# A change to a kernel

A Trainium2 kernel in raw Bass. Each change is traced through the code before it is run; then its result is given, and at the end why.

## The inputs

The reference program's inputs, by name, type and shape:

~~~text
x: float32 [2, 1024, 256]
ctx_1024: float32 [2, 77, 256]
mask_Bx1xSxS2_bk1: bool [2, 1, 1024, 77]
mask_Bx1xSxS2_ik1: int32 [2, 1, 1024, 77]
mask_BxSxS2_ik1: int32 [2, 1024, 77]
mask_BxS2_bf1: bool [2, 77]
L0_xattn_Wq: float32 [256, 256]
L0_xattn_bq: float32 [256]
L0_xattn_Wk: float32 [256, 256]
L0_xattn_bk: float32 [256]
L0_xattn_Wv: float32 [256, 256]
L0_xattn_bv: float32 [256]
L0_xattn_Wo: float32 [256, 256]
L0_xattn_bo: float32 [256]
L0_ffn_gate_w: float32 [8, 256]
L0_ffn_gate_b: float32 [8]
L0_ffn_expert_w: float32 [8, 256, 256]
L0_ffn_expert_b: float32 [8, 256]
L1_xattn_wq: float32 [256, 256]
L1_xattn_wk: float32 [256, 256]
L1_xattn_wv: float32 [256, 256]
L1_xattn_wo: float32 [256, 256]
L1_xattn_bo: float32 [256]
L1_ffn_rhs: float32 [256, 256]
L2_xattn_gamma: float32 [256]
L2_xattn_beta: float32 [256]
L2_ffn_gate_weight: float32 [8, 256]
L2_ffn_e_score_correction_bias: float32 [8]
L2_ffn_gate_proj: float32 [8, 128, 256]
L2_ffn_up_proj: float32 [8, 128, 256]
L2_ffn_down_proj: float32 [8, 256, 128]
L3_xattn_Wq: float32 [256, 1024]
L3_xattn_Wk: float32 [256, 256]
L3_xattn_Wv: float32 [256, 256]
L3_xattn_Wo: float32 [1024, 256]
L3_xattn_rel_pos_bias: float32 [16, 768]
L3_ffn_router_w: float32 [256, 8]
L3_ffn_router_b: float32 [8]
L3_ffn_w1: float32 [8, 256, 1024]
L3_ffn_b1: float32 [8, 1024]
L3_ffn_w2: float32 [8, 1024, 256]
L3_ffn_b2: float32 [8, 256]
L3_ffn_ow1: float32 [256, 1024]
L3_ffn_ob1: float32 [1024]
L3_ffn_ow2: float32 [1024, 256]
L3_ffn_ob2: float32 [256]
~~~

## The kernel

This version passes the check below. Parts that the changes do not touch are left out, as marked.

~~~python
from contextlib import ExitStack
import numpy as np
import concourse.bass as bass
from concourse import mybir
P = 128
ALU = mybir.AluOpType
ACT = mybir.ActivationFunctionType
F32 = mybir.dt.float32
BF16 = mybir.dt.bfloat16
I32 = mybir.dt.int32
U32 = mybir.dt.uint32
U8 = mybir.dt.uint8
AX = mybir.AxisListType.X
ds = bass.ds
B, S, D = 2, 1024, 256
T = B * S
NT = T // P
XW = 260
# ... lines 19 to 21 left out
RW = 32
HALF = NT // 2
PAD = 4
KC = D // P
SK = 77
H = 16
HD = D // H
HPB = 6
ROWS = 32
GROUPS = P // ROWS
# ... lines 32 to 34 left out
NEG = -float(2 ** 100)
EPS = 1e-5
NBLK = -(-H * SK // P)
VHEADS = 2 * HPR
# ... lines 39 to 49 left out
def wait(eng, sem, value):
    if not is_static(value) or value > 0:
        eng.wait_ge(sem, value)
def pipeline(eng, step, first, lo, hi, last, turn=2):
    for t in range(first, lo):
        step(t, t % 2)
    with eng.Fori(0, (hi - lo) // turn) as j:
        for u in range(turn):
            step(j * turn + (lo + u), (lo + u) % 2)
    for t in range(hi, last):
        step(t, t % 2)
# ... lines 61 to 71 left out
def sb(c, name, shape, dt=F32):
    return c.stage_ctx.enter_context(c.nc.sbuf_tensor(name, shape, dt))
# ... lines 74 to 76 left out
def run_stage(c, stage, last=False):
# ... lines 78 to 83 left out
def xt(c, i):
    return c.x[:, ds(i * XW, D)]
def mean_of(c, i):
    return c.mean[:, ds(i, 1)]
def rstd_of(c, i):
    return c.rstd[:, ds(i, 1)]
def bst_of(c, i):
    return c.bst[:, ds(i * 6, 6)]
def dve_variance(c, chain, ve_ready, bst=None):
    nv = c.nc.vector
# ... lines 94 to 98 left out
    chain(nv.scalar_tensor_tensor(out=c.ve[:, :], in0=c.ve[:, :], scalar=0.25, in1=c.ve[:, :],
                                  op0=ALU.mult, op1=ALU.mult))
    chain(nv.scalar_tensor_tensor(out=c.ve[:, :], in0=c.rstd[:, :], scalar=1.0 / D, in1=c.ve[:, :],
                                  op0=ALU.mult, op1=ALU.add))
    nv.tensor_scalar(c.ve[:, :], c.ve[:, :], EPS, None, ALU.add).then_inc(ve_ready, 1)
def dve_rstd(c, dve, chain, ve_ready, std_ready, bst=None):
    dve_variance(c, chain, ve_ready, bst)
    dve.wait_ge(std_ready, 1 if bst is None else 2)
# ... lines 107 to 110 left out
def load_stage(c, d):
# ... lines 112 to 121 left out
    with nc.Block() as block:
# ... lines 123 to 135 left out
        def _(act):
            act.dma_start(c.ident[:, :], d["c_ident"]).then_inc(ident_in, 16)
# ... lines 138 to 143 left out
            act.wait_ge(c.mask_in, 16)
# ... lines 145 to 151 left out
        def _(dve):
# ... lines 153 to 162 left out
            nv.tensor_copy(c.identb[:, :], c.ident[:, :]).then_inc(identb_ok, 1)
# ... lines 164 to 197 left out
        def _(pe):
# ... lines 199 to 205 left out
            for m in range(KC):
                last = nt.matmul(c.ps[5][:, m * P:(m + 1) * P], rsw[:, m, :], c.ident[:, :], start=True, stop=True)
# ... lines 208 to 211 left out
            last.then_inc(cx_ps, 1)
def sp_attn16_inputs(c, sp, d, w):
    for k, name in enumerate(("Wk", "Wv", "Wq", "Wo")):
        sp.dma_start(c.W[k][:, :, :], d[w[name]].rearrange("(k p) n -> p k n", p=P)).then_inc(c.w_in, 16)
    sp.dma_start(c.bo[:, :], d[w["bo"]].partition_broadcast(P)).then_inc(c.w_in, 16)
    if "bq" in w:
        sp.dma_start(c.bq[:, :], d[w["bq"]]).then_inc(c.w_in, 16)
        sp.dma_start(c.bk[:, :], d[w["bk"]]).then_inc(c.w_in, 16)
        sp.dma_start(c.bv[:, :], d[w["bv"]].partition_broadcast(P)).then_inc(c.w_in, 16)
# ... lines 221 to 228 stand in the diff
def attn16(c, n, has_bias, scale, n_in):
    nc = c.nc
    L = f"a{n}_"
    KT = sb(c, L + "KT", [P, KC, B * SK])
    KB = sb(c, L + "KB", [P, KC, B, HPR, SK])
    VB = sb(c, L + "VB", [P, B, NBLK, VHEADS * HD])
    V = sb(c, L + "V", [SK, B, D])
    rden = [sb(c, L + f"rden{b}", [P, H]) for b in range(2)]
    vsel, maskT = c.vsel, c.maskT
    names = ("k_ps", "k_sb", "kb_ok", "v_ps", "v_sb", "vb_ps", "v_raw", "ve_ok", "std_ok", "rstd_ok", "chain",
             "ln_ok", "lnT_ps", "lnT_ok", "q_ps", "qT_ok", "s_ps", "mx_ok", "shiftA", "shiftB", "exp_ok", "den_ok", "rd_ok",
             "norm_ok", "pT_ps", "pT_ok", "pv_ps", "oT_ok", "y_ps", "y_used", "biased")
    (k_ps, k_sb, kb_ok, v_ps, v_sb, vb_ps, v_raw, ve_ok, std_ok, rstd_ok, chain_s,
     ln_ok, lnT_ps, lnT_ok, q_ps, qT_ok, s_ps, mx_ok, shiftA, shiftB, exp_ok, den_ok, rd_ok,
     norm_ok, pT_ps, pT_ok, pv_ps, oT_ok, y_ps, y_used, biased) = [sem(c, L + s) for s in names]
    w_in = c.w_in
    sview = c.psall[:, 0:GROUPS * 512].rearrange("p (r n) -> p r n", r=GROUPS)[:, :, 0:HPB4 * SK]
# ... lines 246 to 253 left out
    with nc.Block() as block:
        @block.gpsimd
        def _(pool):
            pool.wait_ge(rstd_ok, 1)
            def layer_norm(i, b):
                wait(pool, lnT_ps, i - 1)
                nc.gpsimd.tensor_scalar(c.ln[b][:, :], xt(c, i), mean_of(c, i), rstd_of(c, i),
                                        ALU.subtract, ALU.mult).then_inc(ln_ok, 1)
            def output_bias(i):
                pool.wait_ge(ln_ok, i + 1)
                nc.gpsimd.tensor_tensor(xt(c, i), xt(c, i), c.bo[:, :], ALU.add).then_inc(biased, 1)
# ... lines 265 to 272 left out
            pool.wait_ge(w_in, 16 * n_in)
# ... lines 274 to 281 left out
        def _(dve):
# ... lines 283 to 285 left out
            dve.wait_ge(w_in, 16 * n_in)
            dve.wait_ge(v_ps, 1)
            src = bank_v[0:SK, :].rearrange("k (b n) -> k b n", b=B)
# ... lines 289 to 291 left out
            else:
                nv.tensor_copy(V[:, :, :], src).then_inc(v_raw, 1)
# ... lines 294 to 302 left out
            for q in range(3):
                dve.wait_ge(vb_ps, q + 1)
                j0, j1 = q * VPART, min((q + 1) * VPART, NBLK)
                src = bank_vb[q][:, 0:(j1 - j0) * B * VHEADS * HD].rearrange("p (j b g e) -> p j b g e", b=B, g=VHEADS, e=HD)
# ... lines 307 to 311 left out
            def step(t, b):
                if inside(t):
                    dve.wait_ge(s_ps, t + 1)
                    nv.reduce_max(c.mx[:, :].rearrange("p (r h) -> p r h", r=GROUPS),
                                  sview.rearrange("p r (h k) -> p r h k", k=SK), AX).then_inc(mx_ok, 1)
                    wait(dve, pT_ps, (t - 1) * PG)
                    dve.wait_ge(mx_ok, t + 1)
                    for u, done in ((0, shiftA), (1, shiftB)):
                        r = slice(2 * u, 2 * u + 2)
                        nv.tensor_tensor(c.prob[b].rearrange("p (r h k) -> p r h k", r=GROUPS, k=SK)[:, r],
                                         sview[:, r].rearrange("p r (h k) -> p r h k", k=SK),
                                         c.mx[:, :].rearrange("p (r h) -> p r h", r=GROUPS)[:, r].unsqueeze(3)
                                         .to_broadcast([P, 2, HPB4, SK]), ALU.subtract).then_inc(done, 1)
                if inside(t - 2):
                    dve.wait_ge(y_ps, t - 1)
                    dve.wait_ge(biased, t - 1)
                    nv.tensor_tensor(xt(c, t - 2), xt(c, t - 2), bank_y[:, 0:D], ALU.add).then_inc(y_used, 1)
                    dve.wait_ge(y_used, t - 1)
                    nv.bn_stats(bst_of(c, t - 2), xt(c, t - 2))
                if inside(t):
                    dve.wait_ge(exp_ok, t * 2 + 2)
                    nv.reduce_sum(c.den[:, :], heads(c.prob[b]), AX).then_inc(den_ok, 1)
                    dve.wait_ge(den_ok, t + 1)
                    wait(dve, norm_ok, t - 1)
                    nv.reciprocal(rden[b][:, :], c.den[:, :]).then_inc(rd_ok, 1)
            pipeline(dve, step, 0, 4, NT - 2, NT + 2)
        @block.scalar
        def _(act):
# ... lines 340 to 348 left out
            def lnT_copy(i, b):
                act.wait_ge(lnT_ps, i + 1)
                wait(act, q_ps, i - 1)
                na.activation(c.lnT[b][:, :], bank_t[:, 0:D], ACT.Copy).then_inc(lnT_ok, 1)
# ... lines 353 to 362 left out
            def oT_copy(i, b):
                act.wait_ge(pv_ps, i + 1)
                wait(act, y_ps, i - 1)
                na.activation(c.oT[b][:, :], bank_o[:, 0:D], ACT.Copy).then_inc(oT_ok, 1)
            def exps(i, b):
                for u, ready in ((0, shiftA), (1, shiftB)):
                    act.wait_ge(ready, i + 1)
                    cols = slice(u * (H // 2) * SK, (u + 1) * (H // 2) * SK)
                    na.activation(c.prob[b][:, cols], c.prob[b][:, cols], ACT.Exp, scale=scale).then_inc(exp_ok, 1)
            def pT_copy(i, b):
                wait(act, pv_ps, i - 1)
                for g, (j0, j1) in enumerate(PGROUPS):
                    act.wait_ge(pT_ps, i * PG + (g + 1))
                    na.activation(c.pT[b][:, j0 * P:j1 * P], bank_pT[g][:, 0:(j1 - j0) * P],
                                  ACT.Copy).then_inc(pT_ok, 1)
# ... lines 378 to 380 left out
            def step(t, b):
                if inside(t - 2):
                    oT_copy(t - 2, b)
                if inside(t + 1):
                    q_copy(t + 1, 1 - b)
                if inside(t):
                    exps(t, b)
                if inside(t - 1):
                    pT_copy(t - 1, 1 - b)
                if inside(t + 2):
                    lnT_copy(t + 2, b)
            pipeline(act, step, 0, 4, NT - 2, NT + 2)
        @block.tensor
        def _(pe):
            nt = nc.tensor
            pe.wait_ge(w_in, 16 * n_in)
# ... lines 397 to 414 left out
            def lnT(i, b):
                pe.wait_ge(ln_ok, i + 1)
# ... lines 417 to 419 left out
                last.then_inc(lnT_ps, 1)
            def queries(i, b):
                pe.wait_ge(lnT_ok, i + 1)
# ... lines 423 to 427 left out
            def scores(i, b, q0):
# ... lines 429 to 434 left out
                for half in range(KC):
                    for r in range(GROUPS):
                        rows = slice(r * ROWS, (r + 1) * ROWS)
# ... lines 438 to 442 left out
            def prob_transpose(i, b):
                pe.wait_ge(norm_ok, i + 1)
                for g, (j0, j1) in enumerate(PGROUPS):
# ... lines 446 to 449 left out
                    for j in range(j0, j1):
                        rows = min(P, H * SK - j * P)
# ... lines 452 to 454 left out
            def weighted_values(i, b):
                pe.wait_ge(pT_ok, i * PG + PG)
                for j, pair in PV_ORDER:
                    m, g, rows = pair // GROUPS, pair % GROUPS, min(P, H * SK - j * P)
# ... lines 459 to 474 left out
            def step(t, b):
                if inside(t):
                    q0 = b * S + (t // 2) * P if is_static(t) else t * (P // 2) + (b * S - b * (P // 2))
                    scores(t, b, q0)
                if inside(t - 2):
                    weighted_values(t - 2, b)
                if inside(t + 1):
                    queries(t + 1, 1 - b)
                if inside(t - 2):
                    project(t - 2, b)
                if inside(t + 2):
                    lnT(t + 2, b)
                if inside(t - 1):
                    if is_static(t) and t == 1:
                        pe.wait_ge(v_sb, 3)
                    prob_transpose(t - 1, 1 - b)
            pipeline(pe, step, 0, 4, NT - 2, NT + 2)
# ... lines 492 to 546 stand in the diff
    return ap.unsqueeze(2).to_broadcast([P, NT, g])
def top1(c, chain, l, g, hot, tmp, m):
    nv = c.nc.vector
    chain(nv.reduce_max(m, l, AX))
    chain(nv.tensor_tensor(tmp, l, bc(m, g), ALU.is_equal))
    chain(nv.tensor_tensor(tmp, tmp, c.down[:, 0:NT * g].rearrange("p (i g) -> p i g", g=g)
                           if g == 8 else c.down4[:, 0:NT * g].rearrange("p (i g) -> p i g", g=g), ALU.mult))
    chain(nv.reduce_max(c.first[:, :], tmp, AX))
    chain(nv.tensor_tensor(hot, tmp, bc(c.first[:, :], g), ALU.is_equal))
def top2(c, chain, l, g, keep, l2, tmp, m):
    nv = c.nc.vector
    m2 = c.m2[:, :]
    top1(c, chain, l, g, keep, tmp, m)
    chain(nv.scalar_tensor_tensor(out=l2, in0=keep, scalar=NEG, in1=l, op0=ALU.mult, op1=ALU.add))
    top1(c, chain, l2, g, l2, tmp, m2)
    chain(nv.tensor_tensor(keep, keep, l2, ALU.add))
def g8(t):
    return t[:, :].rearrange("p (i g) -> p i g", g=8)
# ... lines 565 to 576 stand in the diff
    with nc.Block() as block:
        @block.sync
        def _(sp):
            sp.dma_start(gw[:, :, :], d["L0_ffn_gate_wT"].rearrange("(k p) e -> p k e", p=P)).then_inc(s["router_in"], 16)
            sp.dma_start(gb[:, :], d["L0_ffn_gate_b"].partition_broadcast(P)).then_inc(s["router_in"], 16)
            sp.dma_start(eb[:, :], d["L0_ffn_expert_b"]).then_inc(s["w_in"], 16)
            for k in range(KC):
                sp.dma_start(W[:, k, :].rearrange("p (e n) -> p e n", e=8),
                             d["L0_ffn_expert_w"][:, k * P:(k + 1) * P, :].rearrange("e p n -> p e n")
                             ).then_inc(s["w_in"], 16)
            sp_attn16_inputs(c, sp, d, ATTN1)
            sp_mask(c, sp, d, ATTN1, B * S)
            sp.dma_start(mraw2, d["maskT2"]).then_inc(s["mask2_in"], 16)
            sp.dma_start(c.xd[:, :].rearrange("(p r) n -> p r n", p=P),
                         c.hole3[:, :].unsqueeze(1).to_broadcast([P, (E3 * CAP + OVX * P) // P, XW])).then_inc(c.holes, 16)
            part = XROWS // P // 8
            for j in range(8):
                sp.dma_start(c.xd2[j * part * P:(j + 1) * part * P, :].rearrange("(p r) n -> p r n", r=part),
                             c.hole[:, :].unsqueeze(1).to_broadcast([P, part, XW])).then_inc(c.holes, 16)
        @block.vector
        def _(dve):
# ... lines 598 to 607 stand in the diff
            chain(nv.tensor_tensor(gates, gates, l, ALU.mult))
# ... lines 609 to 617 stand in the diff
                    for o in range(2):
                        src = c.ps[p][:, o * D:(o + 1) * D]
                        gate = c.gates[:, ds(i * 8 + (2 * p + o), 1)]
                        if p == 0:
                            ins = nv.tensor_scalar(c.acc[o][:, :], src, gate, None, ALU.mult)
                        else:
                            dve.wait_ge(s["acc"], i * 8 + (2 * p + o - 1))
                            ins = nv.scalar_tensor_tensor(out=c.acc[o][:, :], in0=src, scalar=gate,
                                                          in1=c.acc[o][:, :], op0=ALU.mult, op1=ALU.add)
                        ins.then_inc(s["acc"], 1)
                dve.wait_ge(s["acc"], i * 8 + 8)
                dve.wait_ge(s["bias_ps"], i + 1)
                nv.tensor_tensor(xt(c, i), xt(c, i), c.acc[1][:, :], ALU.add)
                nv.tensor_tensor(c.acc[0][:, :], c.ps[4][:, 0:D], c.acc[0][:, :], ALU.add).then_inc(s["y_used"], 1)
                dve.wait_ge(s["y_used"], i + 1)
                nv.tensor_tensor(xt(c, i), xt(c, i), c.acc[0][:, :], ALU.add).then_inc(s["x_ok"], 1)
# ... lines 634 to 640 stand in the diff
            act_ln_all(c, act, s)
            def step(i, b):
                wait(act, s["bias_ps"], i - 1)
                na.activation(c.lnT[b][:, :].rearrange("p (k n) -> p k n", k=KC), lnT_tile(c, i),
                              ACT.Copy).then_inc(s["tile_in"], 1)
            step(0, 0)
# ... lines 647 to 672 stand in the diff
                                         W[:, k, p * 512:(p + 1) * 512], start=(k == 0), stop=(k == KC - 1))
                    last.then_inc(s["e_ps"], 1)
            def bias(i, b):
                pe.wait_ge(s["gtile_in"], i + 1)
                wait(pe, s["y_used"], i)
                nt.matmul(c.ps[4][:, 0:D], gTs[b][:, :], eb[:, :], start=True, stop=True).then_inc(s["bias_ps"], 1)
            def step(i, b):
                products(i, b)
                bias(i, b)
            products(0, 0)
            pe.wait_ge(s["gates_ok"], 1)
            for i in range(NT):
                last = nt.transpose(c.ps[4 + i // 4][0:8, (i % 4) * P:(i % 4 + 1) * P], c.gates[:, i * 8:(i + 1) * 8],
# ... lines 686 to 694 stand in the diff
YR = 4
HOLE = 4 * T
NP = NT // 2
HB, DH, G = 16, 64, 4
HPG = HB // G
NB = -(-HB * SK // P)
LASTB = HB * SK - (NB - 1) * P
def gqa_kv_weights(c):
    return c.W[0], c.Wall[:, KC * D:3 * KC * D].rearrange("p (k g r e) -> p k g r e", k=KC, g=G, r=2)
# ... lines 704 to 709 left out
def expert_rows(c, o):
    return (c.lnk[:, :], c.lnT_all[:, :, :].rearrange("p k n -> p (k n)"))[o]
def expert_results(c, sp, k):
    for o in range(2):
        sp.dma_start(expert_rows(c, o)[:, k * 4 * D:(k + 1) * 4 * D].rearrange("p (i n) -> p i n", n=D),
                     c.yd2[o * T + k * 4 * P:o * T + (k + 1) * 4 * P, :].rearrange("(i p) n -> p i n", p=P)
                     ).then_inc(c.back_in[k], 16)
def middle(c, d):
# ... lines 718 to 720 left out
    qT = [c.qT[b][:, :].bitcast(BF16) for b in range(2)]
# ... lines 722 to 730 left out
    rw, gb = sb(c, "m2_rw", [P, KC, RW]), sb(c, "m2_gb", [P, 8])
# ... lines 732 to 759 left out
    s = sems(c, "m_", "chain", "ve_ok", "std_ok", "norm_in", "router_in", "w_in", "xc_ok", "sc_ok",
# ... lines 761 to 776 left out
    with nc.Block() as block:
        @block.sync
        def _(sp):
            sp.dma_start(bet[:, :], d["L2_xattn_beta"].partition_broadcast(P)).then_inc(s["norm_in"], 16)
            sp.dma_start(rw[:, :, :], d["L2_ffn_gate_weightT"].rearrange("(k p) e -> p k e", p=P)).then_inc(s["router_in"], 16)
            sp.dma_start(gb[:, :], d["L2_ffn_e_score_correction_bias"].partition_broadcast(P)).then_inc(s["router_in"], 16)
            sp.dma_start(upf[:, :], d["c_upper"]).then_inc(s["router_in"], 16)
            sp.dma_start(tid[:, :], d["c_tid"]).then_inc(s["router_in"], 16)
            sp.dma_start(steps[:, :, :], d["c_steps2"].partition_broadcast(P)).then_inc(s["router_in"], 16)
            sp.dma_start(bidx[:, :], d["c_bidx"].partition_broadcast(P)).then_inc(s["router_in"], 16)
            for k in range(KC):
                for o, name in enumerate(("gate_projT", "up_projT")):
                    sp.dma_start(WGU[:, k, :].rearrange("p (e r n) -> p e r n", r=2, n=P)[:, :, o, :],
                                 d["L2_ffn_" + name][k * P:(k + 1) * P, :].rearrange("p (e n) -> p e n", n=P)
                                 ).then_inc(s["w_in"], 16)
            sp.dma_start(WD[:, :], d["L2_ffn_down_projT"]).then_inc(s["w_in"], 16)
            sp.dma_start(Wk3, d["L3_xattn_Wk"].rearrange("(k p) n -> p k n", p=P)).then_inc(c.w_in, 16)
            wv = d["L3_xattn_Wv"].rearrange("(k p) (g e) -> p k g e", p=P, g=G)
            for k in range(KC):
                for o in range(2):
                    sp.dma_start(Wv3[:, k, :, o, :], wv[:, k, :, :]).then_inc(c.w_in, 16)
# ... lines 798 to 804 left out
            for b in range(NB2):
# ... lines 806 to 809 left out
                sp.dma_start(xb[:, b % RING, :], c.xd2[ds(r0, P), :]).then_inc(x_in[b % RING], 16)
# ... lines 811 to 815 left out
        def _(pool):
# ... lines 817 to 820 left out
            def shift(p):
                pool.wait_ge(s["xT_ps"], p + 1)
                pool.wait_ge(s["stA"], 2 * p + 2)
                ng.tensor_tensor(xp(p), xp(p), bet[:, :].unsqueeze(1).to_broadcast([P, 2, D]), ALU.add).then_inc(s["bet_ok"], 1)
# ... lines 825 to 849 left out
        def _(dve):
# ... lines 851 to 860 left out
            def absmax(h):
                dve.wait_ge(s["xc_ok"], 4 * h + 4)
                chain(nv.tensor_reduce(out=am[:, 4 * h:4 * h + 4],
                                       in_=c.lnk[:, 4 * h * D:(4 * h + 4) * D].rearrange("p (i n) -> p i n", n=D),
                                       axis=AX, op=ALU.max, apply_absolute_value=True))
# ... lines 866 to 881 left out
            def stats(p):
                dve.wait_ge(s["xa_ok"], p + 1)
                for i in (2 * p, 2 * p + 1):
                    nv.bn_stats(bst_of(c, i), xt(c, i)).then_inc(s["stA"], 1)
# ... lines 886 to 914 left out
            def maxima(p):
                two = slice(2 * p, 2 * p + 2)
                dve.wait_ge(s["s_ps"], p + 1)
                nv.tensor_reduce(out=nmx[:, two], in_=bank_s[p % 2][:, 0:2 * SK].rearrange("p (i k) -> p i k", k=SK),
                                 axis=AX, op=ALU.max, negate=True).then_inc(s["nm_ok"], 1)
# ... lines 920 to 932 left out
            def last_stats(p):
                for i in (2 * p, 2 * p + 1):
                    dve.wait_ge(s["x_ok"], i + 1)
                    nv.bn_stats(bst_of(c, i), xt(c, i)).then_inc(s["stC"], 1)
# ... lines 937 to 941 left out
            def router_tables():
                dve.wait_ge(s["router_in"], 16 * 6)
# ... lines 944 to 959 left out
            back = lambda n: slice((PAD - n) * 8, (PAD + HALF - n) * 8)
# ... lines 961 to 963 left out
            def logit_scale(u):
                dve.wait_ge(s["back_ps"], u + 1)
                nv.tensor_tensor(c.lgt[:, eights(u)].rearrange("p (g t e) -> p g t e", t=2, e=8),
                                 bank_back.rearrange("p (t g e) -> p g t e", t=2, e=RW)[:, :, :, 0:8],
                                 rstd["C"][:, half(u)].rearrange("p (g t) -> p g t", t=2).unsqueeze(3)
                                 .to_broadcast([P, 4, 2, 8]), ALU.mult).then_inc(s["lg_ok"], 1)
# ... lines 970 to 1177 left out
        def _(act):
            na = nc.scalar
            act_std(c, act, s["ve_ok"], s["std_ok"])
            def rounded(p):
                act.wait_ge(s["sc_ok"], p // 2 + 1)
                wait(act, s["rT_ps"], p - 1)
                for i in (2 * p, 2 * p + 1):
                    na.activation(r[p % 2][:, i % 2, :], lnk2[:, i, :], ACT.Identity, scale=linv[:, i:i + 1],
                                  bias=rnd[:, :]).then_inc(s["r_ok"], 1)
            def qT_copy(p):
                act.wait_ge(s["rT_ps"], p + 1)
                wait(act, s["y8_ps"], p - 1)
                na.activation(qT[p % 2][:, :], bank_rT, ACT.Identity, bias=unr[:, :]).then_inc(s["qT_ok"], 1)
            def xT_copy(n):
                p = n % NP
                act.wait_ge(s["xT_ps"], n + 1)
                for i in range(2):
                    na.activation(lnT_tile(c, 2 * p + i), bank_xT[:, i * D:(i + 1) * D].rearrange("p (k n) -> p k n", k=KC),
                                  ACT.Copy).then_inc(s["xT_ok"], 1)
            def sqrt(n, u):
                act.wait_ge(s["ve" + n], u + 1)
                bias = 0.0 if n == "B" else epsc[:, :]
                na.activation(var[n][2][:, half(u)], var[n][1][:, half(u)], ACT.Sqrt, bias=bias).then_inc(s["std" + n], 1)
            def exps(p):
                act.wait_ge(s["nb_ok"], p + 1)
                wait(act, s["pT_ps"], p - 1)
                for i in (2 * p, 2 * p + 1):
                    na.activation(c.prob[p % 2][:, i % 2 * SK:i % 2 * SK + SK], bank_s[p % 2][:, i % 2 * SK:i % 2 * SK + SK],
                                  ACT.Exp, bias=nb[:, i:i + 1], scale=rstd["A"][:, i:i + 1],
                                  accum_out=rsum[:, i:i + 1]).then_inc(s["exp_ok"], 1)
            def pT_copy(p):
# ... lines 1209 to 1212 left out
                na.activation(pTs[p % 2][0:SK, :], bank_pT, ACT.Copy).then_inc(s["pT_ok"], 1)
            def pv_copy(p):
                act.wait_ge(s["pv_ps"], p + 1)
                na.activation(c.lnk[:, 2 * p * D:2 * p * D + 2 * D], bank_vg, ACT.Copy).then_inc(s["pv_ok"], 1)
            def logits_copy(u):
                act.wait_ge(s["lg_ps"], u + 1)
                na.activation(lgT[u][:, :], bank_lg, ACT.Copy).then_inc(s["lgT_ok"], 1)
            def scores(u):
                act.wait_ge(s["lg_ok"], u + 1)
                na.activation(c.lg[:, eights(u)], c.lgt[:, eights(u)], ACT.Sigmoid).then_inc(s["score_ok"], 1)
# ... lines 1223 to 1288 left out
            def bT_copy(b):
                act.wait_ge(s["bT_ps"], b + 1)
                wait(act, s["gu_ps"], b - 1)
                na.activation(xT[b % 2][:, :], c.ps[2 + b % 2][:, 0:D], ACT.Copy).then_inc(s["bT_ok"], 1)
# ... lines 1293 to 1297 left out
            def hT_copy(b):
                act.wait_ge(s["hT_ps"], b + 1)
                wait(act, s["y_ps"], b - 1)
                na.activation(hT[b % 2][:, :], c.ps[4 + b % 2][:, 0:P], ACT.Copy).then_inc(s["hT_ok"], 1)
# ... lines 1302 to 1330 left out
        def _(pe):
            nt = nc.tensor
            def router_means():
                pe.wait_ge(s["router_in"], 16 * 6)
# ... lines 1335 to 1393 left out
            def logits(u):
                pe.wait_ge(s["xT_ok"], NT + HALF * (u + 1))
                wait(pe, s["lgT_ok"], u)
                for k in range(KC):
                    for g in range(GROUPS):
                        t0 = (u * HALF + 2 * g) * P
                        last = nt.matmul(bank_lg[g * RW:(g + 1) * RW, :], rw[:, k, :], c.lnT_all[:, k, t0:t0 + 2 * P],
                                         start=(k == 0), stop=(k == KC - 1))
                last.then_inc(s["lg_ps"], 1)
# ... lines 1403 to 1506 left out
            for n in range(8):
# ... lines 1508 to 1510 left out
                for o in range(2):
                    rows = slice(o * DH, (o + 1) * DH)
# ... lines 1513 to 1517 left out
            def transpose(b):
                k = b % RING
                pe.wait_ge(x_in[k], 16 * (b // RING + 1))
                wait(pe, s["bT_ok"], b - 1)
                for h in range(KC):
                    last = nt.transpose(c.ps[2 + b % 2][:, h * P:(h + 1) * P], xb[:, k, h * P:(h + 1) * P], c.ident[:, :])
                last.then_inc(s["bT_ps"], 1)
# ... lines 1525 to 1552 left out
def attn_gqa(c, d):
    nc = c.nc
    Wq, C, Sn, KB, VW = c.gWq, c.gC, c.gSn, c.gKB, c.gVW
    mraw = sb(c, "g_mraw", [1, 40], I32)
# ... lines 1557 to 1559 left out
    bias = [sb(c, f"g_bias{j}", [P, HB * SK]) for j in range(2)]
    t1, t2, qr = (sb(c, "g_" + n, [P, HB * DH]) for n in ("t1", "t2", "qr"))
    qT = [sb(c, f"g_qT{b}", [P, HB * DH]) for b in range(2)]
# ... lines 1563 to 1572 left out
    with nc.Block() as block:
# ... lines 1574 to 1587 left out
        def _(pool):
            ng = nc.gpsimd
            def step(t, q):
                b = q % 2
                if inside(t + 1):
                    i = t + 1
                    pool.wait_ge(s["roped"], i + 1)
                    wait(pool, s["qT_ps"], i * 2)
                    ng.tensor_tensor(qr[:, :], t1[:, :], t2[:, :], ALU.add).then_inc(s["rope_ok"], 1)
                if inside(t):
                    pool.wait_ge(s["rd_ok"], t + 1)
                    ng.tensor_tensor(heads(c.prob[b]), heads(c.prob[b]),
                                     rden[b][:, :].unsqueeze(2).to_broadcast([P, HB, SK]), ALU.mult).then_inc(s["p_ok"], 1)
# ... lines 1601 to 1603 left out
        def _(dve):
            nv = nc.vector
            chain = Chain(dve, s["chain"])
            rows = [expert_rows(c, o) for o in range(2)]
# ... lines 1608 to 1685 left out
            def step(t, q):
                b = q % 2
                if inside(t + 1):
                    rope(t + 1, 1 - b)
                if inside(t):
                    shift(t, q)
                if inside(t - 1):
                    residual(t - 1, 1 - b)
                    dve.wait_ge(s["x_ok"], t)
                if inside(t + 3):
                    if t % 4 == 1:
                        inverse((t + 3) // 4)
                    layer_norm(t + 3, 1 - b)
                if inside(t - 1):
                    nv.tensor_copy(c.gap[:, b:b + 1], c.ones[:, 0:1])
                    nv.bn_stats(bst_of(c, t - 1), xt(c, t - 1))
                if inside(t + 7):
                    add_experts(range(4, 7) if t < 0 else (t + 7,))
                if inside(t):
                    sums(t, b)
                if t % 4 == 0 and inside(t + 7):
                    variance((t + 7) // 4)
# ... lines 1708 to 1710 left out
        def _(act):
# ... lines 1712 to 1721 left out
            def qT_copy(i, b):
                wait(act, s["s_ps"], i - 1)
                for u in range(2):
                    act.wait_ge(s["qT_ps"], i * 2 + (u + 1))
                    na.activation(qT[b][:, u * 512:(u + 1) * 512], ring[u][:, :], ACT.Copy).then_inc(s["qT_ok"], 1)
            def exps(t, b):
                act.wait_ge(s["shifted"], t + 1)
                na.activation(c.prob[b][:, :], c.prob[b][:, :], ACT.Exp).then_inc(s["exp_ok"], 1)
# ... lines 1730 to 1739 left out
            def step(t, q):
                b = q % 2
                if inside(t - 1):
                    pT_copy(t - 1, 1 - b)
                if inside(t + 2):
                    lnT_copy(t + 2, b)
                if inside(t):
                    exps(t, b)
                if inside(t + 1):
                    qT_copy(t + 1, 1 - b)
                if t % 4 == 0 and inside(t + 7):
                    deviation((t + 7) // 4)
# ... lines 1752 to 1754 left out
        def _(pe):
            nt = nc.tensor
            def lnT(i, b):
                pe.wait_ge(s["ln_ok"], i + 1)
# ... lines 1759 to 1761 left out
                last.then_inc(s["lnT_ps"], 1)
            def queries(i, b):
                pe.wait_ge(s["lnT_ok"], i + 1)
# ... lines 1765 to 1770 left out
            def q_transpose(i, b):
                pe.wait_ge(s["rope_ok"], i + 1)
                for u in range(2):
                    if u == 0:
                        wait(pe, s["pT_ok"], i * 3 - 3)
                    else:
                        pe.wait_ge(s["lnT_ok"], min(i + 2, NT) if is_static(i) else i + 2)
# ... lines 1778 to 1816 left out
            def step(t, q):
                b = q % 2
                if inside(t):
                    scores(t, b)
                if inside(t - 1):
                    if is_static(t) and t == 1:
                        pe.wait_ge(s["vw_in"], 16 * 2 * B)
                    prob_transpose(t - 1, 1 - b)
                if inside(t + 2):
                    lnT(t + 2, b)
                if inside(t - 1):
                    output(t - 1, 1 - b)
                if inside(t + 1):
                    q_transpose(t + 1, 1 - b)
                if inside(t + 2):
                    queries(t + 2, b)
# ... lines 1833 to 1836 left out
OVX = OVB + 2
MH = HF // P
C2 = CAP - 2 * P
TOKEN_ORDER = [2 * q + b for b in range(B) for q in range(NT // B)]
def moe3(c, d):
# ... lines 1842 to 1870 left out
    s = sems(c, "x_", "router_in", "ve_ok", "std_ok", "chain", "ln_ok", "lnT_ps", "lnT_ok", "lg_ps", "lgT_ok", "logits_ps",
# ... lines 1872 to 1888 left out
    with nc.Block() as block:
        @block.sync
        def _(sp):
            sp.dma_start(rw[:, :, :], d["L3_ffn_router_w"].rearrange("(k p) e -> p k e", p=P)).then_inc(s["router_in"], 16)
            sp.dma_start(rb[:, :], d["L3_ffn_router_b"].partition_broadcast(P)).then_inc(s["router_in"], 16)
            sp.dma_start(upf[:, :], d["c_upper"]).then_inc(s["router_in"], 16)
            sp.dma_start(steps_[:, :], d["c_steps"]).then_inc(s["w_in"], 16)
            sp.dma_start(b1[:, :], d["L3_ffn_b1T"]).then_inc(s["w_in"], 16)
            sp.dma_start(ob1[:, :], d["L3_ffn_ob1T"]).then_inc(s["w_in"], 16)
            sp.dma_start(b2[:, :], d["L3_ffn_b2"].rearrange("e n -> (e n)").partition_broadcast(P)).then_inc(s["w_in"], 16)
            sp.dma_start(ob2[:, :], d["L3_ffn_ob2"].partition_broadcast(P)).then_inc(s["w_in"], 16)
# ... lines 1900 to 1973 left out
        def _(dve):
# ... lines 1975 to 1978 left out
            for k, i in enumerate(TOKEN_ORDER):
                nv.tensor_scalar(c.lnk[:, k * D:(k + 1) * D], xt(c, i), mean_of(c, i), rstd_of(c, i),
                                 ALU.subtract, ALU.mult).then_inc(s["ln_ok"], 1)
                if k == HALF - 1:
                    dve.wait_ge(s["router_in"], 16 * 3)
# ... lines 1984 to 1990 left out
            back = lambda n: slice((PAD - n) * 8, (PAD + HALF - n) * 8)
            last_tile = slice((PAD + HALF - 1) * 8, (PAD + HALF) * 8)
            for u in range(2):
                eights, ones8 = slice(u * HALF * 8, (u + 1) * HALF * 8), slice(u * HALF, (u + 1) * HALF)
                lg, tmp, hot = c.lg[:, eights], c.lgt[:, eights], c.gates[:, eights]
                m, first, down = c.m1[:, ones8], c.first[:, ones8], c.down[:, eights]
                dve.wait_ge(s["logits_ps"], u + 1)
# ... lines 1998 to 2027 left out
            dve.wait_ge(s["w_in"], 16 * 5)
# ... lines 2029 to 2037 left out
            def variance(nblk, done, sem_chain):
# ... lines 2039 to 2041 left out
                sem_chain(nv.tensor_tensor(sve[:, n], st[:, :, 1], st[:, :, 4], ALU.subtract))
# ... lines 2043 to 2048 left out
                nv.tensor_scalar(sve[:, n], sve[:, n], EPS, None, ALU.add).then_inc(done, 1)
# ... lines 2050 to 2076 left out
            def finish(ch, parts, rows):
# ... lines 2078 to 2085 left out
                nv.tensor_tensor(y[:, :], y[:, :], rows, ALU.add).then_inc(s["y_ok"], 1)
# ... lines 2087 to 2106 left out
            def over_normal(n):
# ... lines 2108 to 2110 left out
                nv.tensor_scalar(XLo[:, :], over_rows(n), smean[:, 0:1], srstd[:, 0:1],
                                 ALU.subtract, ALU.mult).then_inc(s["oxl_ok"], 1)
# ... lines 2113 to 2140 left out
        def _(act):
            na = nc.scalar
            act_std(c, act, s["ve_ok"], s["std_ok"])
            for k in range(NT):
                act.wait_ge(s["lnT_ps"], k + 1)
                na.activation(lnT_tile(c, k), c.ps[T3[k % 3]][:, 0:D].rearrange("p (k n) -> p k n", k=KC),
                              ACT.Copy).then_inc(s["lnT_ok"], 1)
                if k == HALF + 1 or k == NT - 1:
                    u = 0 if k < NT - 1 else 1
                    act.wait_ge(s["lg_ps"], u + 1)
                    na.activation(lgT[u][:, :], bank_lg[u][:, 0:2 * P], ACT.Copy).then_inc(s["lgT_ok"], 1)
# ... lines 2152 to 2157 left out
            act.wait_ge(s["w_in"], 16 * 5)
            for e in range(E3):
                if e >= 2:
                    wait(act, s["y_ps"], third(e // 2 - 1) + 1)
                for m in range(MH):
                    act.wait_ge(s["h_ps"], e * MH + (m + 1))
                    na.activation(hT[e % 2][:, m, :], c.ps[2 + m % 4][:, 0:CAP], ACT.Relu,
                                  bias=b1[:, e * MH + m:e * MH + m + 1]).then_inc(s["h_ok"], 1)
# ... lines 2166 to 2170 left out
            def over_hidden(n):
                for u in range(2):
                    act.wait_ge(s["oh_ps"], n * 2 + (u + 1))
                    for m in range(4):
                        last = na.activation(hTo[:, 4 * u + m, :], c.ps[2 + u][:, m * P:(m + 1) * P], ACT.Relu,
                                             bias=ob1[:, 4 * u + m:4 * u + m + 1])
# ... lines 2177 to 2190 left out
        def _(pe):
            nt = nc.tensor
            def ln_transpose(k):
                pe.wait_ge(s["ln_ok"], k + 1)
                wait(pe, s["lnT_ok"], k - 2)
# ... lines 2196 to 2198 left out
                last.then_inc(s["lnT_ps"], 1)
            def logits(u):
                pe.wait_ge(s["lnT_ok"], HALF * (u + 1))
                for k in range(KC):
                    for g in range(GROUPS):
                        t0 = (u * HALF + 2 * g) * P
                        last = nt.matmul(bank_lg[u][g * RW:(g + 1) * RW, 0:2 * P], rw[:, k, :],
                                         c.lnT_all[:, k, t0:t0 + 2 * P], start=(k == 0), stop=(k == KC - 1))
                last.then_inc(s["lg_ps"], 1)
            def logits_back(u):
                pe.wait_ge(s["lgT_ok"], u + 1)
                for t in range(2):
                    last = nt.transpose(bank_back[u][:, t * P:(t + 1) * P], lgT[u][:, t * P:(t + 1) * P], c.ident[:, :])
                last.then_inc(s["logits_ps"], 1)
# ... lines 2213 to 2220 left out
            pe.wait_ge(s["router_in"], 16 * 3)
# ... lines 2222 to 2306 left out
def build(nc, d):
    c = Core()
    with ExitStack() as ctx:
# ... lines 2310 to 2316 left out
        c.ident = sb(c, "ident", [P, P])
# ... lines 2318 to 2329 left out
        c.w_in, c.mask_in = nc.alloc_semaphore(name="w_in"), nc.alloc_semaphore(name="mask_in")
        c.bo, c.bv = sb(c, "bo", [P, D]), sb(c, "bv", [P, D])
        c.vsel = sb(c, "vsel", [P, NBLK * VHEADS])
        c.maskT = sb(c, "maskT", [SK, B * S], BF16)
        c.bq, c.bk = sb(c, "bq", [P, KC]), sb(c, "bk", [P, KC])
        pair = lambda name, shape: [sb(c, f"{name}{b}", shape) for b in range(2)]
        c.ln, c.lnT, c.qT = pair("ln", [P, D]), pair("lnT", [P, D]), pair("qT", [P, D])
        c.oT, c.pT = pair("oT", [P, D]), pair("pT", [P, NBLK * P])
        c.prob_pair = [sb(c, f"prob{b}", [P, MH * CAP]) for b in range(2)]
        c.prob = [t[:, 0:H * SK] for t in c.prob_pair]
        rows = (E3 * CAP + OVX * P, XW)
        c.ids = sb(c, "token_ids", [P, NT], I32)
        c.hole3 = sb(c, "hole3", [P, XW])
        c.maskT2 = sb(c, "maskT2", [SK, B * S], BF16)
# ... lines 2344 to 2351 left out
        c.lnT_all = sb(c, "lnT_all", [P, KC, NT * P])
        c.lnk = sb(c, "lnk", [P, NT * D])
        c.tiled_f = c.lnk[0:SK, 0:HPB * SK]
        c.mraw = c.lnk[0:SK, HPB * SK:HPB * SK + B * S].bitcast(I32)
        c.gates, c.lg, c.lg2, c.lgt, c.choice, c.down = (
            sb(c, n, [P, NT * 8]) for n in ("gates", "lg", "lg2", "lgt", "choice", "down"))
# ... lines 2358 to 2363 left out
        c.ps = [c.psall[:, k * 512:(k + 1) * 512] for k in range(8)]
# ... lines 2365 to 2374 left out
def host_arrays(inputs):
    a = {k: np.ascontiguousarray(v) for k, v in inputs.items()}
    out = {"x": a["x"], "ctx_1024": a["ctx_1024"]}
    out["ctxT"] = np.ascontiguousarray(a["ctx_1024"].transpose(2, 0, 1).reshape(D, B * SK))
    out["maskT0"] = np.ascontiguousarray(a["mask_Bx1xSxS2_bk1"][:, 0].transpose(2, 0, 1)).view(np.int32)
    out["maskT1"] = np.ascontiguousarray(a["mask_Bx1xSxS2_ik1"][:, 0].transpose(2, 0, 1))
# ... lines 2381 to 2383 left out
    out["L0_xattn_Wv"] = np.ascontiguousarray(a["L0_xattn_Wv"][:, cols])
    out["L0_xattn_bv"] = np.ascontiguousarray(a["L0_xattn_bv"][cols])
    out["L0_xattn_Wo"] = np.ascontiguousarray(a["L0_xattn_Wo"][cols])
    for k in ("bq", "bk"):
        out["L0_xattn_" + k] = np.ascontiguousarray(a["L0_xattn_" + k].reshape(KC, P).T)
    rows_head = (np.arange(NBLK)[:, None] * P + np.arange(P)[None]) // SK
    out["c_vsel"] = np.ascontiguousarray(
        (rows_head[:, :, None] == np.array(VHEAD0)[:, None, None] + np.arange(VHEADS)).astype(np.float32)
        .transpose(1, 0, 2).reshape(P, NBLK * VHEADS))
# ... lines 2393 to 2399 stand in the diff
    out["c_down4"] = np.tile(np.arange(4, 0, -1, dtype=np.float32), NT)
    for k in ("wq", "wk", "wv", "wo", "bo"):
        out["L1_xattn_" + k] = a["L1_xattn_" + k]
    out["L1_xattn_wv"] = np.ascontiguousarray(a["L1_xattn_wv"][:, cols])
    out["L1_xattn_wo"] = np.ascontiguousarray(a["L1_xattn_wo"][cols])
    out["L1_ffn_rhsT"] = np.ascontiguousarray(a["L1_ffn_rhs"].T)
    out["maskT2"] = np.ascontiguousarray(a["mask_BxSxS2_ik1"].transpose(2, 0, 1).reshape(SK, B * S))
    out["L2_xattn_gamma"], out["L2_xattn_beta"] = a["L2_xattn_gamma"], a["L2_xattn_beta"]
    out["L2_ffn_gate_weightT"] = np.concatenate([a["L2_ffn_gate_weight"].T, np.zeros((D, RW - 8), np.float32)], axis=1)
    out["c_tid"] = (np.arange(NT) * P + np.arange(P)[:, None]).astype(np.float32)
    out["c_steps2"] = np.ascontiguousarray(np.tile(P * np.arange(NT, dtype=np.float32), (8, 1)))
    out["c_bidx"] = np.arange(NB2, dtype=np.float32)
    out["L2_ffn_e_score_correction_bias"] = a["L2_ffn_e_score_correction_bias"]
    for k in ("gate_proj", "up_proj"):
        out["L2_ffn_" + k + "T"] = np.ascontiguousarray(a["L2_ffn_" + k].transpose(2, 0, 1).reshape(D, -1))
    out["L2_ffn_down_projT"] = np.ascontiguousarray(a["L2_ffn_down_proj"].transpose(2, 0, 1).reshape(P, -1))
    for k in ("Wq", "Wk", "Wv", "Wo"):
        out["L3_xattn_" + k] = a["L3_xattn_" + k]
    rows = np.concatenate([a["mask_BxS2_bf1"].reshape(-1), np.zeros(160 - B * SK, a["mask_BxS2_bf1"].dtype)])
    out["mask3"] = rows.reshape(1, 160).view(np.int32)
    rb = a["L3_xattn_rel_pos_bias"]
    away = np.minimum(np.abs(np.arange(S)[:, None] - np.arange(SK)[None]), rb.shape[1] - 1)
    out["rel_bias"] = np.ascontiguousarray(rb[:, away].transpose(1, 0, 2).reshape(S, HB * SK))
    inv = np.float32(1) / np.float32(10000) ** (np.arange(0, DH, 2, dtype=np.float32) / np.float32(DH))
    angle = np.repeat(np.outer(np.arange(S, dtype=np.float32), inv.astype(np.float32)), 2, axis=-1).astype(np.float64)
# ... lines 2425 to 2451 left out
~~~

## The check

Each version is built for the chip and then run in the instruction-level simulator with its race detector on. The run must end, and the outputs must be finite and agree with the reference within bounds. A version can fail by a data race, a semaphore race, a deadlock, NaN or inf, wrong values, a read of memory that it has not written, or a refusal by the build. The simulator fills memory that was never written with NaN and refuses most reads of bytes that still belong to an earlier tile.

## Change 1, to the kernel above

~~~diff
--- before.py
+++ after.py
@@ -221,8 +221,6 @@
         sp.dma_start(c.vsel[:, :], d["c_vsel"]).then_inc(c.w_in, 16)
 def sp_mask(c, sp, d, w, mask_words):
     sp.dma_start(c.mraw[:, 0:mask_words], d[w["mask"]].rearrange("k b s -> k (b s)")).then_inc(c.mask_in, 16)
-def pool_mask(pool, c, raw, masked_op, done):
-    c.nc.gpsimd.tensor_scalar(c.maskT[:, :], raw, 0.0, NEG, masked_op, ALU.mult).then_inc(done, 1)
 ATTN0 = {k: "L0_xattn_" + k for k in ("Wq", "Wk", "Wv", "Wo", "bq", "bk", "bv", "bo")} | {"mask": "maskT0"}
 ATTN1 = {k: "L1_xattn_" + k.lower() for k in ("Wq", "Wk", "Wv", "Wo", "bo")} | {"mask": "maskT1"}
 N_ATTN0, N_ATTN1 = 9, 5
@@ -492,55 +490,61 @@
 def sems(c, prefix, *names):
     return {n: sem(c, prefix + n) for n in names}
 NORM = ("router_in", "lgT_ps", "lgT_ok", "ve_ok", "std_ok", "chain", "ln_ok", "lnT_ps", "lnT_ok")
-def dve_ln_all(c, dve, s, chain, rows=None):
+def dve_ln_all(c, dve, s, chain):
     dve_rstd(c, dve, chain, s["ve_ok"], s["std_ok"])
     nv = c.nc.vector
-    def step(i, b):
-        if rows is None:
-            wait(dve, s["lnT_ps"], i - 1)
-        out = c.ln[b][:, :] if rows is None else rows[:, ds(i * D, D)]
-        nv.tensor_scalar(out, xt(c, i), mean_of(c, i), rstd_of(c, i), ALU.subtract, ALU.mult).then_inc(s["ln_ok"], 1)
+    rows = c.ln + c.qT
     for i in range(NT):
-        step(i, i % 2)
+        wait(dve, s["lnT_ps"], i - 3)
+        nv.tensor_scalar(rows[i % 4][:, :], xt(c, i), mean_of(c, i), rstd_of(c, i),
+                         ALU.subtract, ALU.mult).then_inc(s["ln_ok"], 1)
 T_BANKS = (4, 6, 7)
-def pe_ln_all(c, pe, s, w, router_in, rows=None):
+BACK_BANKS = (5, 6)
+def pe_ln_all(c, pe, s, w, router_in):
     nt = c.nc.tensor
-    def logits(g):
-        if g == 0:
-            pe.wait_ge(s["router_in"], router_in)
-        pe.wait_ge(s["lnT_ok"], 4 * g + 4)
-        for k in range(KC):
-            last = nt.matmul(c.ps[g][0:8, :], w[:, k, :], c.lnT_all[:, k, g * 512:(g + 1) * 512],
-                             start=(k == 0), stop=(k == KC - 1))
-        last.then_inc(s["lgT_ps"], 1)
-    for t in range(NT):
-        b = t % 2
+    rows = c.ln + c.qT
+    def transposes(t):
         pe.wait_ge(s["ln_ok"], t + 1)
         wait(pe, s["lnT_ok"], t - 2)
         for k in range(KC):
-            src = c.ln[b][:, k * P:(k + 1) * P] if rows is None else rows[:, t * D + k * P:t * D + (k + 1) * P]
-            last = nt.transpose(c.ps[T_BANKS[t % 3]][:, k * P:(k + 1) * P], src, c.ident[:, :])
+            last = nt.transpose(c.ps[T_BANKS[t % 3]][:, k * P:(k + 1) * P], rows[t % 4][:, k * P:(k + 1) * P], c.ident[:, :])
         last.then_inc(s["lnT_ps"], 1)
-        if t % 4 == 1 and t > 4:
-            logits(t // 4 - 1)
-    logits(NT // 4 - 1)
-    for g in range(NT // 4):
-        pe.wait_ge(s["lgT_ok"], g + 1)
-        for i in range(4 * g, 4 * g + 4):
-            last = nt.transpose(c.ps[5][:, i * 8:(i + 1) * 8], c.prob_pair[0][0:8, i * P:(i + 1) * P],
-                                c.ident[0:8, 0:8])
-    last.then_inc(s["logits_ps"], 1)
-def dve_logits(c, dve, s):
-    for g in range(NT // 4):
-        dve.wait_ge(s["lgT_ps"], g + 1)
-        c.nc.vector.tensor_copy(c.prob_pair[0][0:8, g * 512:(g + 1) * 512], c.ps[g][0:8, :]).then_inc(s["lgT_ok"], 1)
+    def logits(u):
+        pe.wait_ge(s["lnT_ok"], HALF * (u + 1))
+        for k in range(KC):
+            for g in range(GROUPS):
+                t0 = (u * HALF + 2 * g) * P
+                last = nt.matmul(c.ps[u][g * RW:(g + 1) * RW, 0:2 * P], w[:, k, :], c.lnT_all[:, k, t0:t0 + 2 * P],
+                                 start=(k == 0), stop=(k == KC - 1))
+        last.then_inc(s["lgT_ps"], 1)
+    def back(u):
+        pe.wait_ge(s["lgT_ok"], u + 1)
+        for t in range(2):
+            last = nt.transpose(c.ps[BACK_BANKS[u]][:, t * P:(t + 1) * P],
+                                c.prob_pair[0][:, (2 * u + t) * P:(2 * u + t + 1) * P], c.ident[:, :])
+        last.then_inc(s["logits_ps"], 1)
+    for t in range(HALF + 2):
+        transposes(t)
+    pe.wait_ge(s["router_in"], router_in)
+    logits(0)
+    for t in range(HALF + 2, NT):
+        transposes(t)
+    back(0)
+    logits(1)
+    back(1)
 def act_ln_all(c, act, s):
     act_std(c, act, s["ve_ok"], s["std_ok"])
     na = c.nc.scalar
+    def logits_copy(u):
+        act.wait_ge(s["lgT_ps"], u + 1)
+        na.activation(c.prob_pair[0][:, u * 2 * P:(u + 1) * 2 * P], c.ps[u][:, 0:2 * P], ACT.Copy).then_inc(s["lgT_ok"], 1)
     for i in range(NT):
         act.wait_ge(s["lnT_ps"], i + 1)
         na.activation(lnT_tile(c, i), c.ps[T_BANKS[i % 3]][:, 0:D].rearrange("p (k n) -> p k n", k=KC),
                       ACT.Copy).then_inc(s["lnT_ok"], 1)
+        if i == HALF + 3:
+            logits_copy(0)
+    logits_copy(1)
 def lnT_tile(c, i):
     return c.lnT_all[:, :, ds(i * P, P)]
 def bc(ap, g):
@@ -565,12 +569,12 @@
 def moe0(c, d):
     nc = c.nc
     W = sb(c, "m0_W", [P, KC, 8 * D])
-    gw = sb(c, "m0_gw", [P, KC, 8])
+    gw = sb(c, "m0_gw", [P, KC, RW])
     gb = sb(c, "m0_gb", [P, 8])
     eb = sb(c, "m0_eb", [8, D])
     gT = sb(c, "m0_gT", [8, NT * P])
     gTs = [sb(c, f"m0_gTs{b}", [8, P]) for b in range(2)]
-    s = sems(c, "m0_", *NORM, "mask2_in", "mask_ok", "w_in", "logits_ps", "max_ok", "exp_ok", "gates_ok", "gT_ps", "gT_ok", "tile_in",
+    s = sems(c, "m0_", *NORM, "mask2_in", "w_in", "logits_ps", "max_ok", "exp_ok", "gates_ok", "gT_ps", "gT_ok", "tile_in",
              "gtile_in", "e_ps", "acc", "bias_ps", "y_used", "x_ok")
     gates = g8(c.gates)
     mraw2 = c.prob_pair[1][0:SK, 0:B * S].bitcast(I32)
@@ -598,10 +602,12 @@
             nv = nc.vector
             chain = Chain(dve, s["chain"])
             dve_ln_all(c, dve, s, chain)
-            dve_logits(c, dve, s)
-            dve.wait_ge(s["logits_ps"], 1)
             l = g8(c.lg)
-            chain(nv.tensor_tensor(l, g8(c.ps[5][:, 0:NT * 8]), gb[:, :].unsqueeze(1).to_broadcast([P, NT, 8]), ALU.add))
+            for u in range(2):
+                dve.wait_ge(s["logits_ps"], u + 1)
+                chain(nv.tensor_tensor(c.lg[:, u * HALF * 8:(u + 1) * HALF * 8].rearrange("p (g t e) -> p g t e", t=2, e=8),
+                                       c.ps[BACK_BANKS[u]][:, 0:2 * P].rearrange("p (t g e) -> p g t e", t=2, e=RW)[:, :, :, 0:8],
+                                       gb[:, :].unsqueeze(1).unsqueeze(1).to_broadcast([P, GROUPS, 2, 8]), ALU.add))
             top2(c, chain, l, 8, gates, g8(c.lg2), g8(c.lgt), c.m1[:, :])
             nv.tensor_tensor(l, l, bc(c.m1[:, :], 8), ALU.subtract).then_inc(s["max_ok"], 1)
             dve.wait_ge(s["exp_ok"], 1)
@@ -609,9 +615,6 @@
             chain(nv.reduce_sum(c.m1[:, :], gates, AX))
             chain(nv.reciprocal(c.m1[:, :], c.m1[:, :]))
             nv.tensor_tensor(gates, gates, bc(c.m1[:, :], 8), ALU.mult).then_inc(s["gates_ok"], 1)
-            for q in range(4):
-                dve.wait_ge(s["gT_ps"], q + 1)
-                nv.tensor_copy(gT[:, q * 512:(q + 1) * 512], c.ps[4 + q][0:8, :]).then_inc(s["gT_ok"], 1)
             def step(i, b):
                 for p in range(4):
                     dve.wait_ge(s["e_ps"], i * 4 + (p + 1))
@@ -634,7 +637,15 @@
                 dve.wait_ge(s["x_ok"], i + 1)
                 nv.tensor_copy(c.gap[:, b:b + 1], c.ones[:, 0:1])
                 nv.bn_stats(bst_of(c, i), xt(c, i))
-            pipeline(dve, step, 0, 0, NT, NT)
+            step(0, 0)
+            step(1, 1)
+            dve.wait_ge(c.mask_in, 32)
+            nv.tensor_scalar(c.maskT[:, :], c.mraw[:, :], 0.0, NEG, ALU.is_equal, ALU.mult)
+            step(2, 0)
+            step(3, 1)
+            dve.wait_ge(s["mask2_in"], 16)
+            nv.tensor_scalar(c.maskT2[:, :], mraw2, 0.0, NEG, ALU.is_equal, ALU.mult)
+            pipeline(dve, step, 4, 4, NT, NT)
         @block.scalar
         def _(act):
             na = nc.scalar
@@ -647,26 +658,28 @@
             step(1, 1)
             act.wait_ge(s["max_ok"], 1)
             na.activation(c.lg[:, :], c.lg[:, :], ACT.Exp).then_inc(s["exp_ok"], 1)
+            for q in range(4):
+                act.wait_ge(s["gT_ps"], q + 1)
+                na.activation(gT[:, q * 512:(q + 1) * 512], c.ps[4 + q][0:8, :], ACT.Copy).then_inc(s["gT_ok"], 1)
             pipeline(act, step, 2, 2, NT, NT)
         @block.gpsimd
         def _(pool):
             def step(i, b):
                 wait(pool, s["bias_ps"], i - 1)
                 nc.gpsimd.tensor_copy(gTs[b][:, :], gT[:, ds(i * P, P)]).then_inc(s["gtile_in"], 1)
-            pool.wait_ge(c.mask_in, 32)
-            pool_mask(pool, c, c.mraw[:, :], ALU.is_equal, s["mask_ok"])
-            pool.wait_ge(s["mask2_in"], 16)
-            nc.gpsimd.tensor_scalar(c.maskT2[:, :], mraw2, 0.0, NEG, ALU.is_equal, ALU.mult).then_inc(s["mask_ok"], 1)
+            pool.wait_ge(s["gT_ok"], 1)
+            step(0, 0)
+            step(1, 1)
             pool.wait_ge(s["gT_ok"], 4)
-            pipeline(pool, step, 0, 2, NT, NT)
+            pipeline(pool, step, 2, 2, NT, NT)
         @block.tensor
         def _(pe):
             nt = nc.tensor
             pe_ln_all(c, pe, s, gw, 16 * 2)
             pe.wait_ge(s["w_in"], 16 * 3)
-            def products(i, b):
+            def products(i, b, parts=range(4)):
                 pe.wait_ge(s["tile_in"], i + 1)
-                for p in range(4):
+                for p in parts:
                     wait(pe, s["acc"], i * 8 - 6 + 2 * p)
                     for k in range(KC):
                         last = nt.matmul(c.ps[p][:, :], c.lnT[b][:, k * P:(k + 1) * P],
@@ -686,9 +699,12 @@
                                     c.ident[:, :])
                 if i % 4 == 3:
                     last.then_inc(s["gT_ps"], 1)
-            pe.wait_ge(s["gT_ok"], 4)
+            products(1, 1, (0, 1))
+            pe.wait_ge(s["gT_ok"], 1)
             bias(0, 0)
-            pipeline(pe, step, 1, 2, NT, NT)
+            products(1, 1, (2, 3))
+            bias(1, 1)
+            pipeline(pe, step, 2, 2, NT, NT)
 NB2 = 2 * NT + 7
 XROWS = (8 * NT + 8) * P
 RING = 8
@@ -2393,7 +2409,7 @@
     out["c_ident"] = np.eye(P, dtype=np.float32)
     out["c_tiled"] = np.tile(np.eye(SK, dtype=np.float32), (1, HPB))
     out["c_hmask"] = np.tile(np.repeat(np.eye(HPR, dtype=np.float32), HD, axis=0), (GROUPS, 1))
-    out["L0_ffn_gate_wT"] = np.ascontiguousarray(a["L0_ffn_gate_w"].T)
+    out["L0_ffn_gate_wT"] = np.concatenate([a["L0_ffn_gate_w"].T, np.zeros((D, RW - 8), np.float32)], axis=1)
     for k in ("gate_b", "expert_w", "expert_b"):
         out["L0_ffn_" + k] = a["L0_ffn_" + k]
     out["c_down"] = np.tile(np.arange(8, 0, -1, dtype=np.float32), NT)
~~~

### Trace

1. Hunks in order.
- `pool_mask` removed.
- `dve_ln_all`: four rows `c.ln + c.qT`, wait `lnT_ps >= i-3`.
- `pe_ln_all`: `BACK_BANKS = (5, 6)`; `logits(u)` writes `c.ps[u]` in four 32-partition groups; `back(u)` transposes `prob_pair[0]` into banks 5 and 6; `dve_logits` removed.
- `act_ln_all`: `logits_copy(u)` from `c.ps[u]` to `prob_pair[0]`.
- `gw` widens to `RW`; `mask_ok` dropped.
- DVE adds `gb` per half from `BACK_BANKS[u]`.
- The `gT` copies leave DVE.
- DVE builds `maskT` and `maskT2` between steps.
- ACT copies `gT` from banks 4 to 7.
- Pool starts after `gT_ok >= 1`.
- `products` takes `parts`.
- PE runs `bias(0,0)` after `gT_ok >= 1` and interleaves tile 1.
- Host pads `gate_wT` to 32 columns.

2. Rows ring. DVE tile i writes `rows[i % 4]`. For i=0..3 the static wait is skipped. For i=4 it waits `lnT_ps >= 1`, raised by the last transpose of tile 0, which read row 0. For i=15 it waits 12, tile 11, row 3. PE reads after `ln_ok >= t+1`. `c.qT` is [P, D] fp32 like `c.ln`. The ring is ordered both ways. The `rows=None` parameter is gone; no other caller is printed.

3. Transpose banks. Tile t uses (4, 6, 7)[t % 3] and waits `lnT_ok >= t-2`, the copy of tile t-3 from the same bank. Tile 13 is in bank 6, 14 in bank 7, 15 in bank 4. Unchanged logic, and the count matches.

4. Progress. PE does tiles 0..9, then `logits(0)` waits `lnT_ok >= 8`, which ACT reaches from `lnT_ps >= 8`. ACT runs `logits_copy(0)` after tile 11, waiting `lgT_ps >= 1`, already issued before tile 10. PE `back(0)` follows tile 15 and needs `lgT_ok >= 1`. `logits(1)` waits `lnT_ok >= 16`; ACT finishes tile 15, then `logits_copy(1)` waits `lgT_ps >= 2`. No cycle forms.

5. Logit banks. `logits(u)` sets `start=(k == 0)` for each g on partitions 32g..32g+31 of bank u. The Trainium skill, "PSUM — Partial Sum Buffer", states that groups in different quadrants of one bank are independent and that different column tiles may write one bank together. M=32 equals `RW`, all 128 partitions × 256 columns are written, and `gw` is fully loaded from the padded array [256, 32]. Accumulation is sound.

6. Back banks. Is bank 6 free for `back(1)`? Its last reader is ACT's copy of tile 13; PE has waited `lnT_ok >= 16` in `logits(1)` before it. Bank 5 for `back(0)` has no other user in this part. DVE reads bank 5 after `logits_ps >= 1` while PE writes banks 1 and 6. `prob_pair[0]` columns 0..255 and 256..511 are each written by ACT before `lgT_ok` releases the reader. Both hazards close on those waits.

7. Layout. Group g holds tiles u·8+2g+t at columns t·128. After the transpose, column t·128 + g·32 + e holds expert e of tile 2g+t. The source view `"p (t g e) -> p g t e"` with e=32, sliced to 8, matches the destination `(g t e)` offset (2g+t)·8. Values land where `g8(c.lg)` expects them. `gb` is covered through PE's `router_in >= 32`, then `logits_ps`.

8. `products(0,0)` overwrites banks 0..3 after `back(1)`, which waited `lgT_ok >= 2`, so ACT's reads of banks 0 and 1 are complete. Gate transposes into banks 4..7 follow `gates_ok`, which DVE raises after its chained reads of banks 5 and 6. Ordered.

9. `gT` copies on ACT. Copy q waits `gT_ps >= q+1` and reads bank 4+q. `bias(0,0)` writes bank 4 after `gT_ok >= 1`, the copy of bank 4. `products` touch banks 0..3 only, so copies of 5..7 meet no writer. ACT order: steps 0, 1, Exp, four copies, then step 2 waiting `bias_ps >= 1`. Pool steps 0 and 1 read `gT` columns 0..255, inside copy 0; step 2 onward follows `gT_ok >= 4`. One engine increments `gT_ok` in queue order, so each count has one meaning.

10. Interleaved tile 1. `products(1,1,(0,1))` waits `acc >= 2` and `acc >= 4`. DVE step 0 needs `e_ps` 1..4 from `products(0,0)` and its own `gates_ok`; it raises `acc` to 8 before waiting `bias_ps >= 1`. So PE passes both waits without `bias(0,0)`. Part (2,3) waits 6 and 8. `e_ps` still rises 5, 6, 7, 8 for p=0..3. `bias(1,1)` waits `gtile_in >= 2` and `y_used >= 1`. ACT step 2 overwrites `lnT[0]` after `bias_ps >= 1`, later in PE order than `products(0,0)`; step 3 overwrites `lnT[1]` after `bias_ps >= 2`, later than both halves of tile 1. Lines 610 to 617 are partly unprinted, the `e_ps` wait is shown. No deadlock and no reuse hazard appear.

11. Loop counts. `pipeline(dve, step, 4, 4, NT, NT)` runs 6 turns for tiles 4..15; PE and Pool run 7 turns for 2..15. Parity `(lo+u) % 2` equals i % 2. Every tile is covered once.

12. Mask instructions on DVE. `c.mraw` aliases `c.lnk`; it is read after `mask_in >= 32`, the same value Pool used, and `dve_ln_all` does not write `lnk`. `mraw2` lies in `prob_pair[1]`, read after `mask2_in >= 16`; the logits use `prob_pair[0]`. An int32 input with bf16 output in SBUF is legal on VectorE, which converts operands to fp32. The neighbours are `bn_stats` before and a `tensor_scalar` into `c.acc[0]` after, sharing no bytes.

13. Who orders the masks against later stages? The two writes carry no `then_inc`. The removed `mask_ok` had no printed waiter, so the order rested on the stage boundary before as well. Later DVE instructions increment `acc` and `x_ok`, and DVE waits on them; the Trainium skill, "PSUM — Partial Sum Buffer", gives VectorE's queue as strict FIFO. The final `bn_stats` of each step is likewise unsignalled and read in the next stage. `run_stage` is left out, so the boundary mechanism cannot be traced. A use of `pool_mask` or `mask_ok` in unprinted lines is also not visible; `load_stage` handles `mask_in >= 16` on ACT.

14. Removed waits. PE lost `gT_ok >= 4`; banks 5..7 get no further write in this stage, and Pool still waits for 4. SBUF grows by 2 × 24 × 4 = 192 bytes per partition.

15. Weighing. No traced access lacks an order, and no wait is unmet. The riskiest new access is `back(1)` writing bank 6, shared with the transpose ring, closed by `pe.wait_ge(s["lnT_ok"], HALF * (u + 1))`. Next come the unsignalled mask writes, which depend on the unprinted stage boundary and could show as a data race. The version is expected to pass.

Verdict before the run: it passes the check (chance of passing: 82 in 100).

### Result

The version failed with a data race.

~~~text
RaceCondition: Single-core race (core 0)
READ(gates) without proper synchronization with prior op WRITE(gates) which is DVE instruction #221, but this READ is only synchronized with DVE instructions through #220.
Prior Instruction I-1396 : DVE TensorTensor wait:S[m0_chain]>=23 out=[dt.float32@gates_set:[[128, 128], [1, 128]]] in=[dt.float32@gates_set:[[128, 128], [1, 128]], dt.float32@m1_set:[[16, 128], [1, 16], [0, 8]]] op=AluOpType.mult  update:S[m0_gates_ok]++1
Current Instruction I-1398 : DVE TensorScalarPtr wait:S[m0_e_ps]>=1 out=[dt.float32@acc0_set:[[256, 128], [1, 256]]] in=[dt.float32@psum_set:[[4096, 128], [1, 256]], dt.float32@gates_set:[[128, 128], [1, 1]]] op0=AluOpType.mult reverse0=False op1=AluOpType.bypass reverse1=False apply_transpose=False is_tensor_scalar_addr=False is_scalar_tensor_tensor=False is_tensor_tensor_scan=False negate_second_output=False  update:S[m0_acc]++1
~~~

## Trying a fix

I-1396, DVE instruction #221, writes `gates` after `m0_chain>=23` and raises `m0_gates_ok`. I-1398, also on DVE, reads a [128, 1] column of `gates` for `acc0`, synchronized only through #220, after waiting `m0_e_ps>=1`. That count comes from `products(0, 0)`, which PE issues before its own `gates_ok` wait, so it says nothing of #221; queue order does not complete the write. The removed DVE loop waited on `gT_ps`, raised by gate transposes behind `gates_ok`; that supplied the order. Moving the copies to ACT dropped it. A repair must make DVE see #221 complete before step 0. A wait on `gates_ok` directly after the write does so once for all sixteen tiles. Among the printed lines, no other reader lost its producer's order with those waits.

~~~diff
--- before.py
+++ after.py
@@ -616,4 +616,5 @@
             chain(nv.reciprocal(c.m1[:, :], c.m1[:, :]))
             nv.tensor_tensor(gates, gates, bc(c.m1[:, :], 8), ALU.mult).then_inc(s["gates_ok"], 1)
+            dve.wait_ge(s["gates_ok"], 1)
             def step(i, b):
                 for p in range(4):
~~~

DVE is the only engine that raises `gates_ok`, once, and the increment stands before the new wait, so the wait is always met and no cycle can form. Every later scalar read of `c.gates` follows it. No memory or semaphore is added. The remaining risk is a second fault that this race hid, most likely the unsignalled writes of `maskT` and `maskT2`, whose readers rest on a stage boundary that is left out. Later `acc` and `x_ok` increments likely cover them. Chance of passing: 90 in 100.

The patched version passed the check.

The pass confirms that the order of the gate write before DVE's first scalar read was all that this check still missed; the patched version was not run on a chip. The patch cures the fault and keeps every part of the change. It gives up only an overlap that was itself the race. The forecast's talk of the stage boundary rests on left-out lines, as it says itself.

## Why change 1 failed

The deciding rule comes from the Trainium skill, "VectorE: DVE Perf Modes": a read-after-write between consecutive DVE instructions is not safe without a semaphore. There a `[P,1]` result of `tensor_reduce`, used as the next instruction's per-partition scalar, was measured stale on trn2. Before the change, the four `gT_ps` waits protected the pair.

On a chip. A stale read could scale tile 0's first product by a gate not yet normalised (not run). The measured case differs from this one, where the scalar is column 0 of a 128-column `tensor_tensor` output.

The trace in hindsight. Step 14 lists the removed waits as "PE lost `gT_ok >= 4`" and omits the four `dve.wait_ge(s["gT_ps"], q + 1)`, which left in the hunk that step 1 noted as "The `gT` copies leave DVE". Step 10 came to the spot, "DVE step 0 needs `e_ps` 1..4 from `products(0,0)` and its own `gates_ok`", and treated `gates_ok` as met, although DVE never waits on it. Its remark that lines 610 to 617 are partly unprinted is false: the diff prints all of them, the gate write and the removed loop included.

Step 13 leaned on strict FIFO together with later increments that DVE waits on; strict FIFO alone, with no such wait between, as in the gates pair, gives issue order and not visibility of a write. Its named risk, the unsignalled mask writes, stands unchanged in the patched version, which passed. Step 12 checked the neighbours of the added mask instructions, but no step checked the pair that the removal made adjacent. Step 15's "No traced access lacks an order" was false. The counts in steps 2, 3 and 11 hold.

To carry over. When a block is moved off an engine in raw Bass, list the waits that leave with it and check the instructions before those waits against the ones after them. If a later one reads what an earlier one wrote, as with a VectorE pointer scalar, that engine itself needs an explicit drain between the two or a wait, either on the writer's completion semaphore or on a semaphore that is raised only behind it, as `gT_ps` was.
